# A change to a kernel

A Trainium2 kernel in Tile for eight cores. Each change is traced through the code before it is run; then its result is given, and at the end why.

## The inputs

From the reference program:

~~~python
kernel_name = 'mk_recurrent_d1_jaxref_r8_ce0326'
~~~

The reference program's inputs, by name, type and shape, before any split over the cores:

~~~text
L0_attn_x: bfloat16 [16, 256, 128]
L0_attn_x_r: bfloat16 [1, 1, 128]
L0_attn_x_w: bfloat16 [1, 1, 128]
L0_attn_x_k: bfloat16 [1, 1, 128]
L0_attn_x_v: bfloat16 [1, 1, 128]
L0_attn_x_a: bfloat16 [1, 1, 128]
L0_attn_x_g: bfloat16 [1, 1, 128]
L0_attn_W_r: bfloat16 [128, 128]
L0_attn_W_w: bfloat16 [128, 128]
L0_attn_W_k: bfloat16 [128, 128]
L0_attn_W_v: bfloat16 [128, 128]
L0_attn_W_a: bfloat16 [128, 128]
L0_attn_W_g: bfloat16 [128, 128]
L0_attn_W_out: bfloat16 [128, 128]
L0_attn_b_out: bfloat16 [128]
L0_attn_gn_w: bfloat16 [128]
L0_attn_gn_b: bfloat16 [128]
L0_ffn_Wg: bfloat16 [4, 128, 4]
L0_ffn_bg: bfloat16 [4, 4]
L0_ffn_W1: bfloat16 [4, 128, 512]
L0_ffn_b1: bfloat16 [4, 512]
L0_ffn_W2: bfloat16 [4, 512, 128]
L0_ffn_b2: bfloat16 [4, 128]
~~~

## The kernel

This version passes the check below. Lines that stand in the diff are not repeated here, as marked.

~~~python
# ... lines 1 to 8 stand in the diff
i32 = mybir.dt.int32
P = 128
T = 4
E = 4
C = 4
R = 4
PRE = "L0_attn_"
# ... lines 16 to 21 stand in the diff
    u = ap.unsqueeze(dim)
    shape = list(u.shape)
    shape[dim] = n
# ... lines 25 to 302 stand in the diff
~~~

## The check

Each version is built for the chip and then run in the instruction-level simulator with its race detector on. The run must end, and the outputs must be finite and agree with the reference within bounds. A version can fail by a data race, a semaphore race, a deadlock, NaN or inf, wrong values, a read of memory that it has not written, or a refusal by the build. The simulator fills memory that was never written with NaN and refuses most reads of bytes that still belong to an earlier tile. Tile gives a tile its slot at its first write; tiles of one tag take their slots in the order in which the code first writes them, while other ready work may be reordered; a deadlock over slots is found when the kernel is built.

## Change 1, to the kernel above

~~~diff
--- before.py
+++ after.py
@@ -1,8 +1,10 @@
 import ml_dtypes
 import numpy as np
 from concourse import mybir
+from concourse.libnrt import PhysicalAddress, get_dma_mask_from_physical, logical_to_physical_core_id
 A = mybir.AluOpType
 F = mybir.ActivationFunctionType
+ET = mybir.EngineType
 X = mybir.AxisListType.X
 bf16 = mybir.dt.bfloat16
 f32 = mybir.dt.float32
@@ -16,6 +18,14 @@
 FFN = "L0_ffn_"
 MIX = ["x_k", "x_v", "x_w", "x_a", "x_r", "x_g"]
 WN = ["W_k", "W_v", "W_w", "W_a", "W_r", "W_g", "W_out"]
+JK, JV, JW, JA, JR, JG = range(6)
+N_WARM = 8
+ITEMS = (
+    [(0, 0, (0, 1)), (0, 0, (2, 3)), (0, 1, (0, 1)), (0, 1, (2, 3))]
+    + [(1, None, (c,)) for c in range(4)]
+    + [(2, None, (c,)) for c in range(4)]
+    + [(3, 0, (0, 1)), (3, 0, (2, 3)), (3, 1, (0, 1)), (3, 1, (2, 3))]
+)
 def input_shard_spec():
     return {"L0_attn_x": (("core_a", "core_b", "hbm"), None, None)}
 def _bc(ap, dim, n):
@@ -25,278 +35,472 @@
     return u.broadcast_to(shape)
 def kernel(tc, ins, outs):
     nc = tc.nc
-    v, g, s, pe = nc.vector, nc.gpsimd, nc.scalar, nc.tensor
-    out = outs[0]
     ident_np = np.eye(P, dtype=np.float32)
     blk = np.kron(np.eye(16, dtype=np.float32), np.full((8, 8), 0.125, np.float32))
     cst_np = np.concatenate([ident_np, ident_np - blk, blk], axis=1).astype(ml_dtypes.bfloat16)
     cst_d = nc.inline_tensor(cst_np, name="cst_tab")
-    thr_np = np.zeros((E, E), np.float32)
-    for e in range(E):
-        for f in range(E):
-            thr_np[e, f] = 0.0 if f < e else (3e38 if f == e else 1e-37)
     with (
         tc.sbuf_pool(name="const", bufs=1) as cp,
         tc.sbuf_pool(name="work", bufs=1) as wp,
-        tc.sbuf_pool(name="hm", bufs=6) as hp,
+        tc.sbuf_pool(name="hm", bufs=5) as hp,
         tc.sbuf_pool(name="rt", bufs=2) as rp,
         tc.psum_pool(name="ph", bufs=3) as ph,
         tc.psum_pool(name="py", bufs=2) as py,
         tc.psum_pool(name="pc", bufs=1) as pc,
     ):
-        x_t = cp.tile([P, T, P], bf16, name="x_t")
-        nc.sync.dma_start(
-            out=x_t[:], in_=ins["L0_attn_x"][:, :, :].flatten().rearrange("(p t d) -> p t d", p=P, t=T)
-        )
-        cst = cp.tile([P, 3 * P], bf16, name="cst")
-        s.dma_start(out=cst[:], in_=cst_d[:, :])
-        ident, img, blk8 = cst[:, 0:P], cst[:, P : 2 * P], cst[:, 2 * P : 3 * P]
-        w1 = [cp.tile([P, 512], bf16, name=f"w1_{e}") for e in range(E)]
-        w2 = [cp.tile([P, C, P], bf16, name=f"w2_{e}") for e in range(E)]
-        vec = cp.tile([P, P], bf16, name="vec")
-        bgp = cp.tile([P, R * E], bf16, name="bgp")
-        b2p = cp.tile([P, E, P], bf16, name="b2p")
-        bop = cp.tile([P, P], bf16, name="bop")
-        wg = cp.tile([P, R, E], bf16, name="wg")
-        ones = cp.tile([P, P], bf16, name="ones")
-        for t_ in (vec, bgp, b2p, bop):
-            v.memset(t_[:], 0.0)
-        v.memset(ones[:], 0.0)
-        v.memset(ones[0:1, :], 1.0)
-        W1, W2 = ins[FFN + "W1"], ins[FFN + "W2"]
-        nc.sync.dma_start(out=w1[0][:], in_=W1[0, :, :])
-        s.dma_start(out=vec[16:32, :], in_=ins[FFN + "b1"][:, :].rearrange("e (c f) -> (e c) f", c=C))
-        g.dma_start(out=wg[:], in_=ins[FFN + "Wg"][:, :, :].rearrange("r h e -> h r e"))
-        g.dma_start(out=bgp[0:1, :], in_=ins[FFN + "bg"][:, :].flatten().unsqueeze(0))
-        g.dma_start(out=b2p[0:1, :, :], in_=ins[FFN + "b2"][:, :].unsqueeze(0))
-        for j, n in enumerate(MIX):
-            g.dma_start(out=vec[j : j + 1, :], in_=ins[PRE + n][0, :, :])
-        g.dma_start(out=vec[6:7, :], in_=ins[PRE + "gn_w"][:].unsqueeze(0))
-        g.dma_start(out=vec[7:8, :], in_=ins[PRE + "gn_b"][:].unsqueeze(0))
-        g.dma_start(out=bop[0:1, :], in_=ins[PRE + "b_out"][:].unsqueeze(0))
-        for e in range(E):
-            if e:
-                nc.sync.dma_start(out=w1[e][:], in_=W1[e, :, :])
-            nc.sync.dma_start(out=w2[e][:], in_=W2[e, :, :].rearrange("(c f) h -> f c h", c=C))
-        wa = cp.tile([P, 7, P], bf16, name="wa")
-        for j, n in enumerate(WN):
-            s.dma_start(out=wa[:, j, :], in_=ins[PRE + n][:, :])
-        thr = cp.tile([P, E, E], f32, name="thr")
-        for e in range(E):
-            for f in range(E):
-                g.memset(thr[:, e, f : f + 1], float(thr_np[e, f]))
-        eps = cp.tile([P, 1], f32, name="eps")
-        v.memset(eps[:], 1e-5)
-        st = wp.tile([P, T, 6], f32, name="st")
-        mv = wp.tile([P, T, 2], f32, name="mv")
-        for t in range(T):
+        with tc.manual_schedule(engines={ET.PE, ET.Activation, ET.DVE, ET.SP}):
+            res = _body(tc, ins, cst_d, cp, wp, hp, rp, ph, py, pc)
+        _gather(tc, outs[0], res, wp)
+def _body(tc, ins, cst_d, cp, wp, hp, rp, ph, py, pc):
+    nc = tc.nc
+    v, g, s, pe = nc.vector, nc.gpsimd, nc.scalar, nc.tensor
+    x_t = cp.tile([P, T, P], bf16, name="x_t")
+    cst = cp.tile([P, 3 * P], bf16, name="cst")
+    ident, img, blk8 = cst[:, 0:P], cst[:, P : 2 * P], cst[:, 2 * P : 3 * P]
+    w1 = cp.tile([P, E, 512], bf16, name="w1")
+    w2 = cp.tile([P, E, C, P], bf16, name="w2")
+    vecb = cp.tile([P, P], bf16, name="vecb")
+    vecm = cp.tile([P, P], bf16, name="vecm")
+    bgp = cp.tile([P, R * E], bf16, name="bgp")
+    b2p = cp.tile([P, P], bf16, name="b2p")
+    bop = cp.tile([P, P], bf16, name="bop")
+    wg = cp.tile([P, R, E], bf16, name="wg")
+    ones = cp.tile([P, P], bf16, name="ones")
+    wz = cp.tile([P, 512], bf16, name="wz")
+    wa = cp.tile([P, 7, P], bf16, name="wa")
+    W1, W2 = ins[FFN + "W1"], ins[FFN + "W2"]
+    nc.sync.dma_start(out=x_t[:], in_=ins["L0_attn_x"][:, :, :].flatten().rearrange("(p t d) -> p t d", p=P, t=T))
+    s.dma_start(out=cst[:], in_=cst_d[:, :])
+    v.memset(wz[:], 0.0)
+    v.memset(vecb[:], 0.0)
+    s.dma_start(out=vecb[0:16, :], in_=ins[FFN + "b1"][:, :].rearrange("e (c f) -> (e c) f", c=C))
+    nc.sync.dma_start(out=w1[:, 0, :], in_=W1[0, :, :])
+    nc.sync.dma_start(out=w2[:, 0, :, :], in_=W2[0, :, :].rearrange("(c f) h -> f c h", c=C))
+    nc.sync.dma_start(out=w1[:, 1:4, :], in_=W1[1:4, :, :].rearrange("e h f -> h e f"))
+    for e in range(1, E):
+        nc.sync.dma_start(out=w2[:, e, :, :], in_=W2[e, :, :].rearrange("(c f) h -> f c h", c=C))
+    for j, n in enumerate(WN):
+        nc.sync.dma_start(out=wa[:, j, :], in_=ins[PRE + n][:, :])
+    g.memset(bgp[:], 0.0)
+    g.memset(b2p[:], 0.0)
+    g.dma_start(out=wg[:], in_=ins[FFN + "Wg"][:, :, :].rearrange("r h e -> h r e"))
+    g.dma_start(out=bgp[0:1, :], in_=ins[FFN + "bg"][:, :].flatten().unsqueeze(0))
+    g.dma_start(out=b2p[0:4, :], in_=ins[FFN + "b2"][:, :])
+    g.memset(vecm[:], 0.0)
+    g.memset(bop[:], 0.0)
+    for j, n in enumerate(MIX):
+        g.dma_start(out=vecm[j : j + 1, :], in_=ins[PRE + n][0, :, :])
+    g.dma_start(out=vecm[6:7, :], in_=ins[PRE + "gn_w"][:].unsqueeze(0))
+    g.dma_start(out=vecm[7:8, :], in_=ins[PRE + "gn_b"][:].unsqueeze(0))
+    g.dma_start(out=bop[0:1, :], in_=ins[PRE + "b_out"][:].unsqueeze(0))
+    eps = cp.tile([P, 1], f32, name="eps")
+    v.memset(eps[:], 1e-5)
+    v.memset(ones[:], 0.0)
+    v.memset(ones[0:1, :], 1.0)
+    thr = cp.tile([P, E, E], f32, name="thr")
+    v.memset(thr[:], 1e-37)
+    for e in range(E):
+        if e:
+            v.memset(thr[:, e, 0:e], 0.0)
+        v.memset(thr[:, e, e : e + 1], 3e38)
+    cw_pad = [cp.tile([P, T, P], bf16, name=f"cwp{i}") for i in range(2)]
+    for t_ in cw_pad:
+        g.memset(t_[:], 0.0)
+    for i in range(N_WARM):
+        hw = ph.tile([P, 512], f32, name="h")
+        pe.matmul(hw[:], lhsT=wz[:, 0:P], rhs=wz[:], start=True, stop=True)
+    st = wp.tile([P, T, 6], f32, name="st")
+    mv = wp.tile([P, T, 2], f32, name="mv")
+    sd = wp.tile([P, T], f32, name="sd")
+    rs = wp.tile([P, T], f32, name="rs")
+    xn = wp.tile([P, T, P], bf16, name="xn")
+    cur = [pc.tile([P, 2, P], f32, name=f"cur{i}") for i in range(2)]
+    xseq = wp.tile([P, 2, 257], bf16, name="xseq")
+    g.memset(xseq[:, :, 0:1], 0.0)
+    def stats(hf):
+        for t in (2 * hf, 2 * hf + 1):
             v.bn_stats(out=st[:, t, :], in_=x_t[:, t, :])
-        for t in range(T):
+        for t in (2 * hf, 2 * hf + 1):
             v.bn_aggr(out=mv[:, t, :], in_=st[:, t, :])
-        sd = wp.tile([P, T], f32, name="sd")
-        s.activation(out=sd[:], in_=mv[:, :, 1], func=F.Sqrt, bias=eps[:])
-        rs = wp.tile([P, T], f32, name="rs")
-        v.reciprocal(out=rs[:], in_=sd[:])
-        xn = wp.tile([P, T, P], bf16, name="xn")
-        for t in range(T):
+        k = slice(2 * hf, 2 * hf + 2)
+        s.activation(out=sd[:, k], in_=mv[:, k, 1], func=F.Sqrt, bias=eps[:])
+    def norm(hf):
+        k = slice(2 * hf, 2 * hf + 2)
+        v.reciprocal(out=rs[:, k], in_=sd[:, k])
+        for t in (2 * hf, 2 * hf + 1):
             v.tensor_scalar(
                 out=xn[:, t, :], in0=x_t[:, t, :], scalar1=mv[:, t, 0:1], scalar2=rs[:, t : t + 1],
                 op0=A.subtract, op1=A.mult,
             )
-        cur_tm = wp.tile([P, T, P], f32, name="cur_tm")
-        g.tensor_copy(cur_tm[:], xn[:])
-        curp = pc.tile([P, T, P], f32, name="curp")
+            pe.matmul(
+                cur[hf][:, t % 2, :], lhsT=xn[:, t, :], rhs=ident, start=(t % 2 == 0), stop=False,
+                skip_group_check=True,
+            )
+    curTs = {}
+    def cast(r, hf):
+        if hf == 0:
+            curTs[r] = hp.tile([P, T, P], bf16, name="curT", bufs=2)
+        v.tensor_copy(curTs[r][:, 2 * hf : 2 * hf + 2, :], cur[hf][:])
+    stats(0)
+    stats(1)
+    norm(0)
+    vtb = pc.tile([P, P], bf16, name="vtb", tag="m")
+    pe.transpose(vtb[:], vecb[:], ident)
+    b1t = cp.tile([P, 16], f32, name="b1t")
+    v.tensor_copy(b1t[:], vtb[:, 0:16])
+    cast(0, 0)
+    hts, hms, ys = {}, {}, {}
+    def ht():
+        return ph.tile([P, 512], f32, name="h")
+    def mm1(r, k):
+        e, hf, cs = ITEMS[k]
+        h = hts[r, k] = ht()
+        curT = curTs[r]
+        for i, c in enumerate(cs):
+            if hf is None:
+                o, rhs = h[:], curT[:].rearrange("h t p -> h (t p)")
+            else:
+                o = h[:, 256 * i : 256 * i + 256]
+                rhs = curT[:, 2 * hf : 2 * hf + 2, :].rearrange("h t p -> h (t p)")
+            pe.matmul(o, lhsT=w1[:, e, c * P : (c + 1) * P], rhs=rhs, start=True, stop=True)
+    def act(r, k):
+        e, hf, cs = ITEMS[k]
+        h = hts.pop((r, k))
+        hm = hms[r, k] = hp.tile([P, 512], bf16, name="hm")
+        w = 512 // len(cs)
+        for i, c in enumerate(cs):
+            s.activation(
+                out=hm[:, w * i : w * i + w], in_=h[:, w * i : w * i + w], func=F.Gelu_apprx_tanh,
+                bias=b1t[:, e * C + c : e * C + c + 1],
+            )
+    def yt(r, e, hf):
+        key = (r, e, hf if e == 3 else None)
+        if key not in ys:
+            ys[key] = py.tile([P, 2 if e == 3 else T, P], f32, name="y", padded_shape=None) if False else py.tile(
+                [P, T, P], f32, name="y"
+            )
+        return ys[key]
+    def mm2(r, k):
+        e, hf, cs = ITEMS[k]
+        hm = hms.pop((r, k))
+        y = yt(r, e, hf)
+        first_of_bank = {0: 0, 1: 4, 2: 8}.get(e, 12 if hf == 0 else 14) == k
+        tiles = range(T) if hf is None else (2 * hf, 2 * hf + 1)
+        n = 0
+        for i, c in enumerate(cs):
+            for j, t in enumerate(tiles):
+                col = (256 * i if hf is not None else 0) + j * P
+                pe.matmul(
+                    y[:, t, :], lhsT=hm[:, col : col + P], rhs=w2[:, e, c, :],
+                    start=(first_of_bank and n == 0), stop=(c == C - 1), skip_group_check=True,
+                )
+                n += 1
+    lgs = {}
+    def logits(r, hf):
+        if hf == 0:
+            lgs[r] = pc.tile([P, T, E], f32, name="lg", tag="m")
+            pe.matmul(
+                lgs[r][:], lhsT=ones[:], rhs=_bc(bgp[:, r * E : (r + 1) * E], 1, T),
+                start=True, stop=False, skip_group_check=True,
+            )
+        for t in (2 * hf, 2 * hf + 1):
+            pe.matmul(
+                lgs[r][:, t, :], lhsT=curTs[r][:, t, :], rhs=wg[:, r, :], start=False, stop=(t == T - 1),
+                skip_group_check=True,
+            )
+    rt = {}
+    def router1(r):
+        l = rp.tile([P, T, E], f32, name="l")
+        v.tensor_copy(l[:], lgs.pop(r)[:])
+        d = rp.tile([P, T, E, E], f32, name="d")
+        v.tensor_tensor(out=d[:], in0=_bc(l[:], 2, E), in1=_bc(l[:], 3, E), op=A.subtract)
+        gt = rp.tile([P, T, E * E], f32, name="gt")
+        v.tensor_tensor(
+            out=gt[:], in0=d[:].rearrange("p t e f -> p t (e f)"),
+            in1=_bc(thr[:].rearrange("p e f -> p (e f)"), 1, T), op=A.is_ge,
+        )
+        rk = rp.tile([P, T, E], f32, name="rk")
+        v.tensor_reduce(out=rk[:], in_=gt[:].rearrange("p t (e f) -> p t e f", e=E), axis=X, op=A.add)
+        m2 = rp.tile([P, T, E], f32, name="m2")
+        v.tensor_scalar(out=m2[:], in0=rk[:], scalar1=1.5, scalar2=0.5, op0=A.is_lt, op1=A.mult)
+        ml = rp.tile([P, T, E], f32, name="ml")
+        v.tensor_tensor(out=ml[:], in0=m2[:], in1=l[:], op=A.mult)
+        sm = rp.tile([P, T], f32, name="sm")
+        v.tensor_reduce(out=sm[:], in_=ml[:], axis=X, op=A.add)
+        df = rp.tile([P, T, E], f32, name="df")
+        v.tensor_tensor(out=df[:], in0=l[:], in1=_bc(sm[:], 2, E), op=A.subtract)
+        rt[r] = (df, m2)
+    cws = {}
+    def router2(r):
+        df, m2 = rt.pop(r)
+        th = rp.tile([P, T, E], f32, name="th")
+        s.activation(out=th[:], in_=df[:], func=F.Tanh)
+        cw = cws[r] = rp.tile([P, T, E], f32, name="cw")
+        v.scalar_tensor_tensor(out=cw[:], in0=th[:], scalar=1.0, in1=m2[:], op0=A.add, op1=A.mult)
+        v.tensor_copy(cw_pad[r % 2][:, :, 0:E], cw[:])
+    def zmul(r, e, hf=None):
+        y = ys.pop((r, e, hf))
+        k = slice(0, T) if hf is None else slice(2 * hf, 2 * hf + 2)
+        z = rp.tile([P, T, P], bf16, name="z", bufs=4)
+        v.tensor_tensor(out=z[:, k, :], in0=y[:, k, :], in1=_bc(cws[r][:, k, e], 2, P), op=A.mult)
+        return z
+    def add(a, b):
+        o = rp.tile([P, T, P], bf16, name="a2", bufs=3)
+        v.tensor_tensor(out=o[:], in0=a[:], in1=b[:], op=A.add)
+        return o
+    def tr_acc(hf, z):
+        for t in (2 * hf, 2 * hf + 1):
+            pe.matmul(
+                cur[hf][:, t % 2, :], lhsT=z[:, t, :], rhs=ident, start=False, stop=False, skip_group_check=True
+            )
+    cwt = {}
+    def cwT(r):
+        p = pc.tile([P, T, P], f32, name="cwtp", tag="m")
         for t in range(T):
-            pe.matmul(curp[:, t, :], lhsT=xn[:, t, :], rhs=ident, start=(t == 0), stop=False, skip_group_check=True)
-        vtp = pc.tile([P, P], bf16, name="vtp", tag="lg")
-        pe.transpose(vtp[:], vec[:], ident)
-        vt = cp.tile([P, 32], f32, name="vt")
-        v.tensor_copy(vt[:], vtp[:, 0:32])
-        curT = hp.tile([P, T, P], bf16, name="curT", bufs=2)
-        v.tensor_copy(curT[:], curp[:])
-        xseq = wp.tile([P, 2, 257], bf16, name="xseq")
-        g.memset(xseq[:, :, 0:1], 0.0)
-        for t in range(T):
-            g.tensor_copy(
-                xseq[:, :, 1 + t : 257 : 4],
-                curT[:, t, :].rearrange("h (s p) -> h s p", s=2),
-            )
-        def router(r, curT):
-            lg = pc.tile([P, T, E], f32, name="lg", tag="lg")
+            pe.matmul(p[:, t, :], lhsT=cw_pad[r % 2][:, t, :], rhs=ident, start=(t == 0), stop=(t == T - 1), skip_group_check=True)
+        o = cwt[r] = rp.tile([P, T, P], bf16, name="cwt")
+        v.tensor_copy(o[:], p[:])
+    def b2acc(r):
+        o = cwt.pop(r)
+        for hf in range(2):
             pe.matmul(
-                lg[:], lhsT=ones[:], rhs=_bc(bgp[:, r * E : (r + 1) * E], 1, T),
-                start=True, stop=False, skip_group_check=True,
-            )
-            for t in range(T):
-                pe.matmul(lg[:, t, :], lhsT=curT[:, t, :], rhs=wg[:, r, :], start=False, stop=(t == T - 1), skip_group_check=True)
-            l = rp.tile([P, T, E], f32, name="l")
-            v.tensor_copy(l[:], lg[:])
-            d = rp.tile([P, T, E, E], f32, name="d")
-            v.tensor_tensor(
-                out=d[:], in0=_bc(l[:], 2, E), in1=_bc(l[:], 3, E), op=A.subtract
-            )
-            gt = rp.tile([P, T, E * E], f32, name="gt")
-            v.tensor_tensor(
-                out=gt[:], in0=d[:].rearrange("p t e f -> p t (e f)"),
-                in1=_bc(thr[:].rearrange("p e f -> p (e f)"), 1, T), op=A.is_ge,
-            )
-            rk = rp.tile([P, T, E], f32, name="rk")
-            v.tensor_reduce(out=rk[:], in_=gt[:].rearrange("p t (e f) -> p t e f", e=E), axis=X, op=A.add)
-            m2 = rp.tile([P, T, E], f32, name="m2")
-            v.tensor_scalar(out=m2[:], in0=rk[:], scalar1=1.5, scalar2=0.5, op0=A.is_lt, op1=A.mult)
-            ml = rp.tile([P, T, E], f32, name="ml")
-            v.tensor_tensor(out=ml[:], in0=m2[:], in1=l[:], op=A.mult)
-            sm = rp.tile([P, T], f32, name="sm")
-            v.tensor_reduce(out=sm[:], in_=ml[:], axis=X, op=A.add)
-            df = rp.tile([P, T, E], f32, name="df")
-            v.tensor_tensor(out=df[:], in0=l[:], in1=_bc(sm[:], 2, E), op=A.subtract)
-            th = rp.tile([P, T, E], f32, name="th")
-            s.activation(out=th[:], in_=df[:], func=F.Tanh)
-            cw = rp.tile([P, T, E], f32, name="cw")
-            v.scalar_tensor_tensor(out=cw[:], in0=th[:], scalar=1.0, in1=m2[:], op0=A.add, op1=A.mult)
-            return cw
-        fin = wp.tile([P, T, P], f32, name="fin")
-        for r in range(R):
-            cw = router(r, curT)
-            acc = None
-            for e in range(E):
-                y = py.tile([P, T, P], f32, name="y")
-                pe.matmul(
-                    y[:], lhsT=ones[:], rhs=_bc(b2p[:, e, :], 1, T),
-                    start=True, stop=False, skip_group_check=True,
-                )
-                for c in range(C):
-                    h = ph.tile([P, 512], f32, name="h")
-                    pe.matmul(h[:], lhsT=w1[e][:, c * P : (c + 1) * P], rhs=curT[:].rearrange("h t p -> h (t p)"), start=True, stop=True)
-                    hm = hp.tile([P, T, P], bf16, name="hm")
-                    s.activation(
-                        out=hm[:].rearrange("f t p -> f (t p)"), in_=h[:], func=F.Gelu_apprx_tanh,
-                        bias=vt[:, 16 + e * C + c : 17 + e * C + c],
-                    )
-                    for t in range(T):
-                        pe.matmul(
-                            y[:, t, :], lhsT=hm[:, t, :], rhs=w2[e][:, c, :], start=False, stop=(c == C - 1),
-                            skip_group_check=True,
-                        )
-                last = r == R - 1
-                if last and e == E - 1:
-                    pre = wp.tile([P, T, P], f32, name="pre")
-                    g.tensor_tensor(out=pre[:], in0=cur_tm[:], in1=acc[:], op=A.add)
-                    for t in range(T):
-                        v.scalar_tensor_tensor(
-                            out=fin[:, t, :], in0=y[:, t, :], scalar=cw[:, t, e : e + 1], in1=pre[:, t, :],
-                            op0=A.mult, op1=A.add,
-                        )
-                    break
-                z = rp.tile([P, T, P], bf16, name="z", bufs=3)
-                v.tensor_tensor(out=z[:], in0=y[:], in1=_bc(cw[:, :, e], 2, P), op=A.mult)
-                if acc is None:
-                    acc = z
-                elif e < E - 1:
-                    a2 = rp.tile([P, T, P], bf16, name="a2", bufs=3)
-                    v.tensor_tensor(out=a2[:], in0=acc[:], in1=z[:], op=A.add)
-                    acc = a2
-                    if e == E - 2 and not last:
-                        for t in range(T):
-                            pe.matmul(curp[:, t, :], lhsT=acc[:, t, :], rhs=ident, start=False, stop=False, skip_group_check=True)
-                else:
-                    for t in range(T):
-                        pe.matmul(curp[:, t, :], lhsT=z[:, t, :], rhs=ident, start=False, stop=False, skip_group_check=True)
-            if r < R - 1:
-                curT = hp.tile([P, T, P], bf16, name="curT", bufs=2)
-                v.tensor_copy(curT[:], curp[:])
-                g.tensor_tensor(out=cur_tm[:], in0=cur_tm[:], in1=acc[:], op=A.add)
-                g.tensor_tensor(out=cur_tm[:], in0=cur_tm[:], in1=z[:], op=A.add)
-        wtp = pc.tile([P, 7, P], bf16, name="wtp", tag="att")
-        for j in range(7):
-            pe.transpose(wtp[:, j, :], wa[:, j, :], ident)
-        wt = cp.tile([P, 7, P], bf16, name="wt")
-        v.tensor_copy(wt[:], wtp[:])
+                cur[hf][:].rearrange("h t p -> h (t p)"), lhsT=b2p[:],
+                rhs=o[:, 2 * hf : 2 * hf + 2, :].rearrange("k t p -> k (t p)"),
+                start=False, stop=False, skip_group_check=True,
+            )
+    M = {}
+    def xcopy(hf):
+        for t in (2 * hf, 2 * hf + 1):
+            g.tensor_copy(xseq[:, :, 1 + t : 257 : 4], curTs[0][:, t, :].rearrange("h (s p) -> h s p", s=2))
+    xms = {}
+    def xmix_all():
         xc = xseq[:, :, 1:257]
         xx = wp.tile([P, 2, 256], bf16, name="xx")
         g.tensor_tensor(out=xx[:], in0=xseq[:, :, 0:256], in1=xc, op=A.subtract)
-        def proj(j):
+        for j in (JK, JA, JV, JW, JR, JG):
             xm0 = wp.tile([P, 2, 256], bf16, name="xm0", bufs=2)
-            g.tensor_scalar(out=xm0[:], in0=xx[:], scalar1=vt[:, j : j + 1], scalar2=None, op0=A.mult)
-            xm = wp.tile([P, 2, 256], bf16, name="xm", bufs=3)
-            g.tensor_tensor(out=xm[:], in0=xm0[:], in1=xc, op=A.add)
-            pp = pc.tile([P, 512], f32, name="pp", tag="att")
-            pe.matmul(pp[:], lhsT=wt[:, j, :], rhs=xm[:].rearrange("d s n -> d (s n)"), start=True, stop=True)
-            return pp
-        kk = wp.tile([P, 512], f32, name="kk")
-        s.activation(out=kk[:], in_=proj(0)[:], func=F.Tanh)
-        uv = wp.tile([P, 512], f32, name="uv")
-        v.scalar_tensor_tensor(out=uv[:], in0=proj(1)[:], scalar=0.25, in1=kk[:], op0=A.mult, op1=A.mult)
-        tw = wp.tile([P, 512], f32, name="tw")
-        s.activation(out=tw[:], in_=proj(2)[:], func=F.Tanh, scale=0.5)
-        dec = wp.tile([P, 2, 256], f32, name="dec")
-        v.tensor_scalar(out=dec[:].rearrange("d s n -> d (s n)"), in0=tw[:], scalar1=-0.5, scalar2=0.5, op0=A.mult, op1=A.add)
+            g.tensor_scalar(out=xm0[:], in0=xx[:], scalar1=M["vt"][:, j : j + 1], scalar2=None, op0=A.mult)
+            xm = xms[j] = wp.tile([P, 512], bf16, name=f"xm{j}")
+            g.tensor_tensor(out=xm[:].rearrange("d (s n) -> d s n", s=2), in0=xm0[:], in1=xc, op=A.add)
+    def vecs():
+        vtm = pc.tile([P, P], bf16, name="vtm", tag="m")
+        pe.transpose(vtm[:], vecm[:], ident)
+        vt = M["vt"] = cp.tile([P, 8], f32, name="vt")
+        v.tensor_copy(vt[:], vtm[:, 0:8])
+        xmix_all()
+    def wtrans():
+        wtp = pc.tile([P, 7, P], bf16, name="wtp", tag="m")
+        for j in range(7):
+            pe.transpose(wtp[:, j, :], wa[:, j, :], ident)
+        wt = M["wt"] = cp.tile([P, 7, P], bf16, name="wt")
+        v.tensor_copy(wt[:], wtp[:])
+        bo2 = M["bo2"] = wp.tile([P, P], bf16, name="bo2")
+        v.tensor_scalar(out=bo2[:], in0=bop[:], scalar1=2.0, scalar2=None, op0=A.mult)
+    def proj(j, pt):
+        pe.matmul(pt[:], lhsT=M["wt"][:, j, :], rhs=xms[j][:], start=True, stop=True)
+        return pt
+    def ptanh(name, pt, scale, dt_):
+        o = M[name] = wp.tile([P, 512], dt_, name=name)
+        s.activation(out=o[:], in_=pt[:], func=F.Tanh, scale=scale)
+    def vproj():
+        pt = proj(JV, pc.tile([P, 512], f32, name="vpj", tag="m"))
+        uv = M["uv"] = wp.tile([P, 512], f32, name="uv")
+        v.scalar_tensor_tensor(out=uv[:], in0=pt[:], scalar=0.25, in1=M["kk"][:], op0=A.mult, op1=A.mult)
+    def ucalc():
+        u = M["u"] = wp.tile([P, 512], f32, name="u")
+        v.scalar_tensor_tensor(out=u[:], in0=M["ta"][:], scalar=1.0, in1=M["uv"][:], op0=A.add, op1=A.mult)
+    def decay():
+        dec = M["dec"] = wp.tile([P, 2, 256], f32, name="dec")
+        v.tensor_scalar(
+            out=dec[:].rearrange("d s n -> d (s n)"), in0=M["tw"][:], scalar1=-0.5, scalar2=0.5, op0=A.mult, op1=A.add
+        )
         v.memset(dec[:, :, 0:1], 0.0)
-        ta = wp.tile([P, 512], f32, name="ta")
-        s.activation(out=ta[:], in_=proj(3)[:], func=F.Tanh, scale=0.5)
-        u = wp.tile([P, 512], f32, name="u")
-        v.scalar_tensor_tensor(out=u[:], in0=ta[:], scalar=1.0, in1=uv[:], op0=A.add, op1=A.mult)
-        sc = wp.tile([P, 512], f32, name="sc")
-        v.tensor_tensor_scan(out=sc[:], data0=dec[:].rearrange("d s n -> d (s n)"), data1=u[:], initial=0.0, op0=A.mult, op1=A.add)
-        tr = wp.tile([P, 512], bf16, name="tr")
-        s.activation(out=tr[:], in_=proj(4)[:], func=F.Tanh, scale=0.5)
-        tg = wp.tile([P, 512], bf16, name="tg")
-        s.activation(out=tg[:], in_=proj(5)[:], func=F.Tanh, scale=0.5)
+    def scan():
+        sc = M["sc"] = wp.tile([P, 512], f32, name="sc")
+        v.tensor_tensor_scan(
+            out=sc[:], data0=M["dec"][:].rearrange("d s n -> d (s n)"), data1=M["u"][:], initial=0.0,
+            op0=A.mult, op1=A.add,
+        )
+    def mcalc():
         m = wp.tile([P, 512], bf16, name="m")
-        v.scalar_tensor_tensor(out=m[:], in0=tr[:], scalar=1.0, in1=sc[:], op0=A.add, op1=A.mult)
-        mcp = pc.tile([P, 512], f32, name="mcp", tag="att")
+        v.scalar_tensor_tensor(out=m[:], in0=M["tr"][:], scalar=1.0, in1=M["sc"][:], op0=A.add, op1=A.mult)
+        mcp = M["mcp"] = pc.tile([P, 512], f32, name="mcp", tag="m")
         pe.matmul(mcp[:], lhsT=img, rhs=m[:], start=True, stop=True)
-        mc = wp.tile([P, 512], bf16, name="mc")
-        v.tensor_copy(mc[:], mcp[:])
+    def mcenter():
+        mc = M["mc"] = wp.tile([P, 512], bf16, name="mc")
+        v.tensor_copy(mc[:], M["mcp"][:])
         sq = wp.tile([P, 512], bf16, name="sq")
         v.tensor_tensor(out=sq[:], in0=mc[:], in1=mc[:], op=A.mult)
-        vp = pc.tile([P, 512], f32, name="vp", tag="att")
+        vp = M["vp"] = pc.tile([P, 512], f32, name="vp", tag="m")
         pe.matmul(vp[:], lhsT=blk8, rhs=sq[:], start=True, stop=True)
+    def rsqrt():
         ve = wp.tile([P, 512], f32, name="ve")
-        v.tensor_scalar(out=ve[:], in0=vp[:], scalar1=0.00064, scalar2=None, op0=A.add)
+        v.tensor_scalar(out=ve[:], in0=M["vp"][:], scalar1=0.00064, scalar2=None, op0=A.add)
         hi = wp.tile([P, 512], i32, name="hi")
         v.tensor_scalar(out=hi[:], in0=ve[:].bitcast(i32), scalar1=1, scalar2=None, op0=A.logical_shift_right)
         y0 = wp.tile([P, 512], f32, name="y0")
-        v.tensor_scalar(out=y0[:].bitcast(i32), in0=hi[:], scalar1=-1.0, scalar2=float(0x5F3759DF), op0=A.mult, op1=A.add)
+        v.tensor_scalar(
+            out=y0[:].bitcast(i32), in0=hi[:], scalar1=-1.0, scalar2=float(0x5F3759DF), op0=A.mult, op1=A.add
+        )
         for it in range(2):
             q1 = wp.tile([P, 512], f32, name="q1")
-            v.scalar_tensor_tensor(out=q1[:], in0=y0[:], scalar=-0.5, in1=y0[:], op0=A.mult, op1=A.mult)
+            g.tensor_tensor(out=q1[:], in0=y0[:], in1=y0[:], op=A.mult)
             q2 = wp.tile([P, 512], f32, name="q2")
-            v.tensor_tensor(out=q2[:], in0=q1[:], in1=ve[:], op=A.mult)
+            g.tensor_tensor(out=q2[:], in0=q1[:], in1=ve[:], op=A.mult)
+            q3 = wp.tile([P, 512], f32, name="q3")
+            g.tensor_scalar(out=q3[:], in0=q2[:], scalar1=-0.5, scalar2=1.5, op0=A.mult, op1=A.add)
             y1 = wp.tile([P, 512], f32, name=f"y1_{it}")
-            v.scalar_tensor_tensor(out=y1[:], in0=q2[:], scalar=1.5, in1=y0[:], op0=A.add, op1=A.mult)
+            g.tensor_tensor(out=y1[:], in0=q3[:], in1=y0[:], op=A.mult)
             y0 = y1
+        M["rstd"] = y0
+    def gnorm():
         mn = wp.tile([P, 512], bf16, name="mn")
-        v.tensor_tensor(out=mn[:], in0=mc[:], in1=y0[:], op=A.mult)
+        v.tensor_tensor(out=mn[:], in0=M["mc"][:], in1=M["rstd"][:], op=A.mult)
         mn2 = wp.tile([P, 512], bf16, name="mn2")
-        v.tensor_scalar(out=mn2[:], in0=mn[:], scalar1=vt[:, 6:7], scalar2=vt[:, 7:8], op0=A.mult, op1=A.add)
-        q = wp.tile([P, 512], bf16, name="q")
-        v.scalar_tensor_tensor(out=q[:], in0=tg[:], scalar=1.0, in1=mn2[:], op0=A.add, op1=A.mult)
-        bo2 = wp.tile([P, P], bf16, name="bo2")
-        v.tensor_scalar(out=bo2[:], in0=bop[:], scalar1=2.0, scalar2=None, op0=A.mult)
-        sp = pc.tile([P, T, P], f32, name="sp", tag="att")
-        pe.matmul(sp[:], lhsT=ones[:], rhs=_bc(bo2[:], 1, T), start=True, stop=False, skip_group_check=True)
+        v.tensor_scalar(
+            out=mn2[:], in0=mn[:], scalar1=M["vt"][:, 6:7], scalar2=M["vt"][:, 7:8], op0=A.mult, op1=A.add
+        )
+        q = M["q"] = wp.tile([P, 512], bf16, name="q")
+        v.scalar_tensor_tensor(out=q[:], in0=M["tg"][:], scalar=1.0, in1=mn2[:], op0=A.add, op1=A.mult)
+    def wout():
+        sp = pc.tile([P, T, P], f32, name="sp", tag="m")
+        pe.matmul(sp[:], lhsT=ones[:], rhs=_bc(M["bo2"][:], 1, T), start=True, stop=False, skip_group_check=True)
         for t in range(T):
-            pe.matmul(sp[:, t, :], lhsT=q[:, t:512:4], rhs=wt[:, 6, :], start=False, stop=(t == T - 1), skip_group_check=True)
-        s2 = wp.tile([P, T, P], f32, name="s2")
+            pe.matmul(
+                sp[:, t, :], lhsT=M["q"][:, t:512:4], rhs=M["wt"][:, 6, :], start=False, stop=(t == T - 1),
+                skip_group_check=True,
+            )
+        s2 = M["s2"] = wp.tile([P, T, P], f32, name="s2")
         v.tensor_scalar(out=s2[:], in0=sp[:], scalar1=0.25, scalar2=None, op0=A.mult)
-        res = wp.tile([P, T, P], bf16, name="res")
-        th = wp.tile([P, T, P], f32, name="thf")
-        vv = wp.tile([P, T, P], f32, name="vv")
-        ww = wp.tile([P, T, P], f32, name="ww")
-        tv = wp.tile([P, T, P], f32, name="tv")
-        for t in range(T):
-            s.activation(out=th[:, t, :], in_=fin[:, t, :], func=F.Tanh, scale=0.5)
-            v.tensor_tensor(out=vv[:, t, :], in0=fin[:, t, :], in1=s2[:, t, :], op=A.mult)
-            v.tensor_tensor(out=ww[:, t, :], in0=vv[:, t, :], in1=x_t[:, t, :], op=A.add)
-            v.tensor_tensor(out=tv[:, t, :], in0=th[:, t, :], in1=vv[:, t, :], op=A.mult)
-            v.tensor_tensor(out=res[:, t, :], in0=tv[:, t, :], in1=ww[:, t, :], op=A.add)
-        every = wp.tile([P, 8, 512], bf16, name="every")
-        rf = res[:].rearrange("p t d -> p (t d)")
-        with tc.collective(replica_groups=[list(range(8))], shared_outs=[every[:]], sems=1) as cc:
-            (recv,) = cc.sems
-            cc.remote_dma_broadcast_einops(every[:], rf, remote_sem=recv, repeat="R p f -> S p R f")
-            cc.wait_inc(recv, 16, acquire=[every[:]])
-        nc.sync.dma_start(
-            out=out[:, :, :].flatten().rearrange("(r p f) -> p r f", r=8, p=P), in_=every[:]
-        )
+    hooks = {
+        (0, 6): [vecs],
+        (0, 9): [wtrans],
+        (1, 8): [vproj, ucalc],
+        (2, 4): [decay, scan],
+        (2, 6): [mcalc],
+        (2, 9): [mcenter],
+        (2, 10): [rsqrt],
+        (3, 9): [gnorm],
+        (3, 10): [wout],
+    }
+    boundary = {
+        0: [(JK, "kk", 1.0, f32), (JA, "ta", 0.5, f32)],
+        1: [(JW, "tw", 0.5, f32), (JR, "tr", 0.5, bf16)],
+        2: [(JG, "tg", 0.5, bf16)],
+    }
+    mm1(0, 0)
+    mm1(0, 1)
+    norm(1)
+    cast(0, 1)
+    xcopy(0)
+    xcopy(1)
+    logits(0, 0)
+    logits(0, 1)
+    mm1(0, 2)
+    router1(0)
+    fin = wp.tile([P, T, P], f32, name="fin")
+    pre = wp.tile([P, T, P], f32, name="pre")
+    res = wp.tile([P, T, P], bf16, name="res")
+    thf = wp.tile([P, T, P], f32, name="thf")
+    vv = wp.tile([P, T, P], f32, name="vv")
+    ww = wp.tile([P, T, P], f32, name="ww")
+    tv = wp.tile([P, T, P], f32, name="tv")
+    def finish1(hf):
+        y = ys.pop((R - 1, 3, hf))
+        for t in (2 * hf, 2 * hf + 1):
+            v.scalar_tensor_tensor(
+                out=fin[:, t, :], in0=y[:, t, :], scalar=cws[R - 1][:, t, 3:4], in1=pre[:, t, :], op0=A.mult, op1=A.add
+            )
+    def finish2(hf):
+        k = slice(2 * hf, 2 * hf + 2)
+        s.activation(out=thf[:, k, :], in_=fin[:, k, :], func=F.Tanh, scale=0.5)
+        eng = g if hf == 0 else v
+        eng.tensor_tensor(out=vv[:, k, :], in0=fin[:, k, :], in1=M["s2"][:, k, :], op=A.mult)
+        eng.tensor_tensor(out=ww[:, k, :], in0=vv[:, k, :], in1=x_t[:, k, :], op=A.add)
+        eng.tensor_tensor(out=tv[:, k, :], in0=thf[:, k, :], in1=vv[:, k, :], op=A.mult)
+        eng.tensor_tensor(out=res[:, k, :], in0=tv[:, k, :], in1=ww[:, k, :], op=A.add)
+    for r in range(R):
+        last = r == R - 1
+        acc = None
+        for k in range(16):
+            act(r, k)
+            if k == 3:
+                router2(r)
+            if k == 13 and not last:
+                tr_acc(0, acc)
+                tr_acc(1, acc)
+            mm2(r, k)
+            if k == 15 and not last:
+                for pt, (j, name, sc_, dt_) in zip(pts, boundary[r]):
+                    ptanh(name, pt, sc_, dt_)
+            if k + 3 < 16:
+                mm1(r, k + 3)
+            if k == 4:
+                z0 = zmul(r, 0)
+            if k == 5:
+                cwT(r)
+            if k == 7:
+                acc = add(z0, zmul(r, 1))
+                if not last:
+                    b2acc(r)
+            if k == 11:
+                acc = add(acc, zmul(r, 2))
+            if last and k == 12:
+                o = cwt.pop(r)
+                for hf in range(2):
+                    fp = pc.tile([P, 2, P], f32, name=f"fin{hf}", tag=f"cur{hf}")
+                    for t in (2 * hf, 2 * hf + 1):
+                        pe.matmul(
+                            fp[:, t % 2, :], lhsT=curTs[r][:, t, :], rhs=ident, start=(t % 2 == 0), stop=False,
+                            skip_group_check=True,
+                        )
+                        pe.matmul(fp[:, t % 2, :], lhsT=o[:, t, :], rhs=b2p[:], start=False, stop=False, skip_group_check=True)
+                    pe.matmul(
+                        fp[:].rearrange("p t d -> p (t d)"), lhsT=ident,
+                        rhs=acc[:, 2 * hf : 2 * hf + 2, :].rearrange("p t d -> p (t d)"),
+                        start=False, stop=True, skip_group_check=True,
+                    )
+                    v.tensor_copy(pre[:, 2 * hf : 2 * hf + 2, :], fp[:])
+            if not last:
+                if k == 13:
+                    z3a = zmul(r, 3, 0)
+                    pts = [proj(boundary[r][0][0], ht())]
+                if k == 14:
+                    tr_acc(0, z3a)
+                    cast(r + 1, 0)
+                    if len(boundary[r]) > 1:
+                        pts.append(proj(boundary[r][1][0], ht()))
+                if k == 15:
+                    z3b = zmul(r, 3, 1)
+                    mm1(r + 1, 0)
+                    mm1(r + 1, 1)
+                    logits(r + 1, 0)
+                    tr_acc(1, z3b)
+                    cast(r + 1, 1)
+                    logits(r + 1, 1)
+                    mm1(r + 1, 2)
+                    router1(r + 1)
+            else:
+                if k == 13:
+                    finish1(0)
+                if k == 15:
+                    finish2(0)
+                    finish1(1)
+                    finish2(1)
+            for f in hooks.get((r, k), ()):
+                f()
+    return res
+def _gather(tc, out, res, wp):
+    nc = tc.nc
+    every = wp.tile([P, 8, T, P], bf16, name="every")
+    groups = [list(range(8))]
+    ov = out[:, :, :].flatten().rearrange("(r p t d) -> p r t d", r=8, p=P, t=T)
+    with tc.collective(replica_groups=groups, shared_outs=[every[:]], sems=2) as cc:
+        cc.remote_dma_broadcast_einops
+        for hf in range(2):
+            k = slice(2 * hf, 2 * hf + 2)
+            cc.remote_dma_broadcast_einops(
+                every[:, :, k, :], res[:, k, :], remote_sem=cc.sems[hf], repeat="R p t d -> S p R t d"
+            )
+            cc.wait_inc(cc.sems[hf], 16, acquire=[every[:, :, k, :]])
+            nc.sync.dma_start(out=ov[:, :, k, :], in_=every[:, :, k, :])
~~~

### Trace

1. Hunks in diff order.
 - Imports and constants: adds `ET`, `JK..JG` and the sixteen `ITEMS`.
 - `kernel`: `hm` goes from 6 to 5 slots, and `tc.manual_schedule` covers PE, Activation, DVE and SP. GpSimd is left to the scheduler.
 - Loads: `vec` splits into `vecb` and `vecm`, `b2p` becomes rows 0 to 3, and `w1`, `w2` become single tiles. `wz` and `cw_pad` are new.
 - PSUM: `h` x3, `y` x2, `cur0`, `cur1`, and tag `m` x1.
 - Rounds: the expert work splits into items, `b2` moves into a matmul on `cwT`, and `cur_tm` disappears. The attention chain is interleaved through `hooks` and `boundary`.
 - `_gather`: two broadcasts on two semaphores, and two output DMAs inside the collective.

2. PSUM space. 3 + 2 + 3 tags gives 8 banks of 2 KiB. `fp` is named `fin{hf}` but carries `tag=f"cur{hf}"`, so it adds a bank only if `cur` has another tag. Old `w1_{e}` tiles were four live tiles in a one-slot pool, so the default tag follows `name`. Hence `cur0` is shared, and the total is exactly 8.

3. Does `fp` wait for a release that never comes? The last writes of `cur[0]` are `tr_acc(0, z3a)` at r=2, k=14, and its last read is `cast(3, 0)`. At r=3 both `b2acc` and `tr_acc` are skipped. The slots are free before k=12 of r=3.

4. `h` slots.
 - Eight warm-up tiles are written on PE only. Items 0, 1, 2 fill three slots before the loop; at k, `act` reads item k before `mm1(k+3)` is issued.
 - At k=13 of r=0, items 14 and 15 are live, so `proj(JK)` takes item 13's slot. At k=14, `proj(JA)` takes item 14's.
 - At k=15, `act(15)` and two `ptanh` calls precede `mm1(1,0)` and `mm1(1,1)`, which take item 15's slot and the first projection's. `mm1(1,2)` takes the second projection's.
 - r=2 has one projection, which leaves more room. No cycle on PE against ACT.

5. `y` slots. e0 starts at k=0 and is read at k=4; e1 starts at 4 and is read at 7; e2 starts at 8, after e0's read, and is read at 11. e3 half 0 starts at 12 after e1's read and is read at 13; half 1 starts at 14 after e2's read and is read at 15. The next round's e0 needs the read at 13. All are issued in order.

6. Tag `m`, one slot. The order is `vtb`, `lg0`, `cwtp`, `vtm`, `wtp`, `lg1`, `cwtp`, `vpj`, `lg2`, `cwtp`, `mcp` (2,6), `vp` (2,9), `lg3`, `cwtp`, `sp`. Each reader precedes the next first write: `mcenter` copies `mcp` before its `vp` matmul, and `rsqrt` reads `vp` at (2,10), before `lg3` at k=15. It closes.

7. Written bits. `mm2` uses `start` once per bank: k=0, 4, 8, 12, 14 with n=0. For e=0, k=0 clears the bank and writes t=0; t=1 finds a clear bit and overwrites; c=1 then adds. At k=2, t=2 and 3 also find clear bits. The Trainium skill's PSUM page says `first_mm` clears the whole bank's bits but not data, so `mm1`'s two one-shot `start=True` matmuls in one `h` bank keep both halves. `fp` starts at t even, adds `b2`, and t odd overwrites first. `cur` starts at t even and later only adds.

8. Arithmetic of the moved bias. `cwT` gives `o` = [expert, token], zero beyond row 3 because `cw_pad` was cleared. `lhsT=b2p`, `rhs=o` gives [h, token], matching `cur`. The last round uses `lhsT=o`, `rhs=b2p`, giving [token, h], matching `pre`. `pre` = bf16 `curT` + bias + acc of e0..e2; `finish1` adds e3 with `cws[3][:, t, 3:4]`. The fp32 `cur_tm` is replaced by one bf16 rounding of the state, on the order of 2^-9 relative, with bf16 output anyway.

9. Items against columns. For a half, h columns are 256*i by c, tokens j*128; `act` uses width 256 and bias e*4+c; `mm2` reads 256*i + j*128. For hf=None, width 512 and j*128. They agree. `b1t` comes from `vtb[:, 0:16]`, with b1 rows 0..15. `vt` columns 0..7 are the mix rows, gn_w, gn_b.

10. First reads.
 - `z3a` holds only half 0 and `tr_acc(0, ...)` reads only that half.
 - `mm1(r+1,0)` and item 1 read half 0, cast at k=14; item 2 follows `cast(r+1,1)`.
 - `kk` and `ta` are written at (0,15) and read at (1,8); `tw` and `tr` at (1,15), read at (2,4) and (2,6); `tg` at (2,15), read at (3,9); `s2` at (3,10), read at k=15.
 - `z` has 4 slots for five per round; the fifth takes `z0`'s, read at k=7.

11. Name collision. In `xmix_all` the scratch is `name="xm0", bufs=2`, and the product is `name=f"xm{j}"`, which for j=JK=0 is also `xm0` with the pool's one buffer. So scratch and `xms[0]` share a tag with different counts. Can that lock?
 - With two slots, scratch JK takes slot 0, `xms[0]` slot 1, and scratch JA slot 0 after the JK add.
 - Scratch JV either reuses slot 0 or, under rotation, waits for slot 1 until `proj(JK)` at (0,13). That matmul needs only `xms[0]` and `wt`, and PE reaches it without later GpSimd work. `xms[3]` is produced by JA before that wait. No cycle.
 - With one slot, the add that frees the scratch would need the same slot, a lock. The printed code does not show how unequal counts are resolved; the first request for the tag is two. This stays an open risk.

12. Engine legality. GpSimd gets only SBUF operands: `xseq`, `xm`, `q1..y1`, `vv..res` of half 0. `cast`, `pre`, `ve` read PSUM on DVE. Every `h` slice stays in one bank. The DVE sums in `add` stay plain `tensor_tensor`, no low-precision reduction.

13. `_gather`. Each half has its own semaphore, sent before its wait of 16, so no core waits before its own send. Destination `every[:, :, k, :]` halves are disjoint, and `acquire` names exactly the half that the output DMA then reads. The out halves are disjoint. The DMA page warns about transfers sharing one semaphore; here each half has its own, and its wait of 16 is for all eight cores' sends. The bare `cc.remote_dma_broadcast_einops` line does nothing.

14. Weighing. Slots, bits, shapes and order close. The riskiest new access is the write of `xms[0]` under tag `xm0`; the first request's `bufs=2` closes it unless the unequal counts shrink the tag or are refused. Next is the output DMA inside the collective, closed by `acquire=[every[:, :, k, :]]`. The forecast is a pass, with a slot deadlock as the main alternative.

Verdict before the run: it passes the check (chance of passing: 66 in 100).

### Result

The version was refused by the build.

~~~text
AssertionError: In a pool, same tags must have the same bufs, align_bytes and offset, but bufs 1 != 2 or align_bytes 32 != 32 or offset None != None for xm0
~~~

## Trying a fix

Step 11 found the collision. In the message, 2 is the scratch's `bufs=2`, 1 the pool default of `xms[0]`, named `xm0` at j=0; alignment and offset agree. Renaming the scratch keeps its two buffers and leaves the six lasting products one tag each.

~~~diff
--- before.py
+++ after.py
@@ -279,5 +279,5 @@
         g.tensor_tensor(out=xx[:], in0=xseq[:, :, 0:256], in1=xc, op=A.subtract)
         for j in (JK, JA, JV, JW, JR, JG):
-            xm0 = wp.tile([P, 2, 256], bf16, name="xm0", bufs=2)
+            xm0 = wp.tile([P, 2, 256], bf16, name="xmt", bufs=2)
             g.tensor_scalar(out=xm0[:], in0=xx[:], scalar1=M["vt"][:, j : j + 1], scalar2=None, op0=A.mult)
             xm = xms[j] = wp.tile([P, 512], bf16, name=f"xm{j}")
~~~

The tag `xmt` has only the scratch, always with two buffers, and `xm0` has only one product with one. The scratch rotates behind its own adds, so it waits for no projection. The rename adds one 1 KiB slot per partition to the work pool, which is small. No other printed name repeats with unequal counts. The refusal came while the body was being traced, so a later build fault, most likely in the collective, may still show. Chance of passing: 76 in 100.

The patched version passed the check.

The pass confirms that the separate tag lifts the refusal, and that no second fault stops the build or the simulated run; the patched version was not run on a chip. The patch cures the fault and keeps all of the change: the scratch keeps two buffers, and no edge or wait is written in. The price is the forecast's 1 KiB per partition.

## Why change 1 failed

A tile requested without `tag=` or `offset=` takes its name as its tag, and all requests for one tag in a pool must agree on `bufs`, alignment and offset. The refusal itself states the second half; no count wins by coming first. The old kernel also gave its pair different counts, `bufs=2` and `bufs=3`, but under the fixed names `xm0` and `xm`, which never met.

On a chip. The build refuses this version, so no program exists and nothing reaches a chip.

The trace in hindsight. Step 11 found the exact collision and computed that `xms[0]` and the scratch "share a tag with different counts". It then asked only whether slots could lock, with two slots or with one, and left the unequal counts as an "open risk". Step 14 assumed that "the first request's `bufs=2` closes it", a rule that no printed line supports, while itself naming a refusal as one of two ways in which it would not hold. The forecast still ranked a slot deadlock ahead of that refusal.

A contradictory request with no printed rule to reconcile it should have carried the forecast toward a refusal. The pass of the patched version shows that this was the only fault that the check finds.

Step 10 is loose as well: `z` receives five tiles only in rounds with `z3a` and `z3b`; the last round makes three. The conclusion there does not change.

To carry over. When a change names tiles with an f-string, expand the string for every index and compare the results with the other names and tags in the same pool; two tiles under one tag with different `bufs`, alignment or offset are refused by the build.
